# A change to a kernel

A Trainium2 kernel in raw Bass. Each change is traced through the code before it is run; then its result is given, and at the end why.

## The inputs

The reference program's inputs, by name, type and shape:

~~~text
x: float32 [32, 128, 128]
ctx_1024: float32 [32, 128, 128]
L0_xattn_Wi_w: float32 [8, 384]
L0_xattn_Wi_b: float32 [8]
L0_xattn_Wf_w: float32 [8, 384]
L0_xattn_Wf_b: float32 [8]
L0_xattn_gn_w: float32 [128]
L0_xattn_gn_b: float32 [128]
L0_ffn_gate_w: float32 [128, 8]
L0_ffn_w1: float32 [8, 128, 512]
L0_ffn_w2: float32 [8, 512, 128]
L1_xattn_w_q: float32 [128, 1024]
L1_xattn_w_k: float32 [128, 1024]
L1_xattn_w_v: float32 [128, 1024]
L1_xattn_w_o: float32 [1024, 128]
L1_ffn_Win: float32 [128, 64]
L1_ffn_bin_: float32 [64]
L1_ffn_W1: float32 [64, 16]
L1_ffn_b1: float32 [64, 16]
L1_ffn_W2: float32 [64, 16]
L1_ffn_b2: float32 [64]
L1_ffn_Wout: float32 [64, 128]
L1_ffn_bout: float32 [128]
~~~

## The kernel

This version passes the check below. Parts that the changes do not touch are left out, as marked.

~~~python
from contextlib import ExitStack
import concourse.bass as bass
from concourse import mybir
F32 = mybir.dt.float32
F32R = mybir.dt.float32r
BF16 = mybir.dt.bfloat16
U32 = mybir.dt.uint32
ALU = mybir.AluOpType
ACT = mybir.ActivationFunctionType
AX = mybir.AxisListType.X
P = 128
G = 4
T = G * P
H0, D0 = 8, 16
E0, F0 = 8, 512
FC = F0 // P
NU = E0 * FC
H1, D1 = 16, 64
HQ = 4
NK = (H1 // HQ) * G
# ... lines 21 to 28 stand in the diff
    def __init__(self, base, off=0):
        self.base, self.off = base, off
    def count(self, per, n):
# ... lines 32 to 38 left out
        self.sem, self.per = sem, per
    def at(self, g, n=None):
        v = g.count(self.per, self.per if n is None else n)
        return max(v, 0) if isinstance(v, int) else v
# ... lines 43 to 53 left out
def build(nc, x, ctx_in, Wi_w, Wi_b, Wf_w, Wf_b, gn_w, gn_b, gate_w, w1, w2, w_q, w_k, w_v, w_o,
# ... lines 55 to 59 left out
    with ExitStack() as es:
        def sb(name, shape, dt=F32):
            return es.enter_context(nc.sbuf_tensor(name, shape, dt))
# ... lines 63 to 74 stand in the diff
        sel = sb("sel", [ROW2 * 2, 8, P], F32R)
        headmask = sb("headmask", [P, H0])
        expert_no = sb("expert_no", [P, G, E0])
# ... lines 78 to 88 left out
        w1h, w1l = sb("w1h", [P, E0, F0], F32R), sb("w1l", [P, E0, F0], F32R)
        w2h, w2l = sb("w2h", [P, NU, P], F32R), sb("w2l", [P, NU, P], F32R)
        wqk_h, wqk_l = sb("wqk_h", [P, H1, P], F32R), sb("wqk_l", [P, H1, P], F32R)
        wvo_h, wvo_l = sb("wvo_h", [P, H1, P], F32R), sb("wvo_l", [P, H1, P], F32R)
        f_in = sb("f_in", [P, MI * P])
# ... lines 94 to 98 left out
        xhT, cT = sb("xhT", [P, G, P]), sb("cT", [P, G, P])
# ... lines 100 to 103 left out
        mhl = sb("mhl", [ROW2 * 2, G, P], F32R)
        acol, emd = sb("acol", [P, G, H0]), sb("emd", [P, G, H0])
        work = sb("work", [P, 5632])
        qm = work[:, 0:2048].rearrange("p (n h i) -> p n h i", n=2, h=H0)
        ex = work[:, 2048:3072].rearrange("p (n h i) -> p n h i", n=2, h=4)
        pr = work[:, 3072:4608].rearrange("p (n h i) -> p n h i", n=3, h=HQ)
# ... lines 110 to 119 left out
        x2h, x2l = sb("x2h", [P, T], F32R), sb("x2l", [P, T], F32R)
# ... lines 121 to 130 left out
        uh = sb("uh", [P, HQ, T], F32R)
        ul = sb("ul", [P, HQ, T], F32R)
        cA = sb("cA", [P, G, P])
        cTh, cTl = sb("cTh", [P, G, P], F32R), sb("cTl", [P, G, P], F32R)
# ... lines 135 to 137 left out
        pm = sb("pm", [P, 3, 3, HQ])
        xh4T = work[:, 3072:3584]
        fh = work[:, 4608:5632].rearrange("p (n t) -> p n t", n=2)
# ... lines 141 to 169 left out
        d_done, e_added, e_exp = sig("d_done", 2 * G), sig("e_added", 2 * G), sig("e_exp", 2 * G)
        s_done, c_done, h_done = sig("s_done", 2 * G), sig("c_done", 2 * G), sig("h_done", 2 * G)
# ... lines 172 to 181 left out
        up_done, hh_ready, hl_ready = sig("up_done", NU), sig("hh_ready", NU), sig("hl_ready", NU)
        down_done, ymul = sig("down_done", NU), sig("ymul", E0)
        yadd, y_turned, x2_ready = sig("yadd", E0 - 1), sig("y_turned", 1), sig("x2_ready", 1)
        ca_turned, cth_ready, ctl_ready = sig("ca_turned", 1), sig("cth_ready", 1), sig("ctl_ready", 1)
        xh3_ready, xh3_turned = sig("xh3_ready", 1), sig("xh3_turned", 1)
        x3h_ready, x3l_ready = sig("x3h_ready", 1), sig("x3l_ready", 1)
        u_done, uh_ready, ul_ready = sig("u_done", H1), sig("uh_ready", H1), sig("ul_ready", H1)
        v_done, v_ready = sig("v_done", NK), sig("v_ready", NK)
        a_done, a_max, p_sub, p_exp = sig("a_done", NK), sig("a_max", NK), sig("p_sub", NK), sig("p_exp", NK)
# ... lines 191 to 194 left out
        fu_done, fh_ready, fd_done = sig("fu_done", MI), sig("fh_ready", MI), sig("fd_done", MI)
# ... lines 196 to 280 left out
        def _(pool):
# ... lines 282 to 333 left out
            def head_rstd(g, part):
                if part == 0:
                    pool.wait_ge(ln_var[4].sem, ln_var[4].at(g))
                    gp.tensor_tensor(rstd[4][:], sm[:, 5, :], eps_col[:], ALU.add).then_inc(pool_ln[4].sem, 1)
                    pool.wait_ge(pool_ln[4].sem, pool_ln[4].at(g))
                r = rstd[4][:, 8 * part:8 * part + 8]
                gp.tensor_tensor(r, r, neg_half[:, 0:8], ALU.pow).then_inc(ln_rstd[4].sem, 1)
            hb = hn[:].rearrange("p (b h) d -> p b (h d)", b=G)
            row = lambda t: t[:, :].unsqueeze(1).to_broadcast([P, G, P])
# ... lines 343 to 358 left out
            def experts(g, more):
                n = g.shift(1)
                if more:
# ... lines 362 to 364 left out
                if more:
                    masked_queries(n, 1)
                for e in range(2, E0):
                    expert_sum(g, e)
                    if more and e in (3, 4):
                        masked_queries(n, e - 1)
            def attention(g, more):
                n = g.shift(1)
                rsqrt(2, g, mv[2][:, :, 1])
                for k in range(NK):
                    pool.wait_ge(r_ready.sem, r_ready.at(g, k + 1))
                    gp.tensor_tensor(pr[:, k % 3], pr[:, k % 3],
# ... lines 377 to 390 stand in the diff
                pool.wait_ge(stored.sem, stored.at(g.shift(-1)))
                gp.tensor_tensor(x3b[:], x3[:], f_last[:, :].unsqueeze(1).to_broadcast([P, G, P]),
                                 ALU.add).then_inc(x3b_ready.sem, 1)
            def body(g, more, prev):
                experts(g, more)
                attention(g, more)
            def prologue():
# ... lines 398 to 401 left out
                for part in range(4):
                    head_rstd(g, part)
# ... lines 404 to 408 left out
        def _(act):
            sc = nc.scalar
            act.preload_act_table_set("natural_log_exp_and_others")
            def setup():
                act.wait_ge(set_pe, 1)
                sc.activation(wgx[:], TB[:, 0:64], ACT.Copy)
                sc.activation(wgc[:], TB[:, 64:128], ACT.Copy).then_inc(set_act, 1)
                n_pe, n_act = 1, 1
                for w in range(3):
                    for half in range(2):
# ... lines 419 to 421 left out
                        sc.activation(dst, UP[half][:, :], ACT.Copy).then_inc(set_act, 1)
# ... lines 423 to 426 left out
                    for q in range(4):
# ... lines 428 to 430 left out
                        sc.activation(dst, YB[q % 2][:, :].rearrange("p (i d) -> p i d", i=4),
                                      ACT.Copy, scale=scale).then_inc(set_act, 1)
                for e in range(2 * E0):
                    act.wait_ge(stage_in[e % 2], 16 * (e // 2 + 1))
                    hi = w1h[:, e // 2, :] if e % 2 == 0 else w2h[:, FC * (e // 2):FC * (e // 2) + FC, :].rearrange("p c d -> p (c d)")
                    sc.activation(hi, stage[:, e % 2, :], ACT.Copy).then_inc(stage_hi, 1)
            flat = lambda t: t[:].rearrange("p b d -> p (b d)")
            def queries(g):
                act.wait_ge(xh1_turned.sem, xh1_turned.at(g))
                act.wait_ge(s_done.sem, s_done.at(g.shift(-1)))
                sc.activation(flat(xhT), TB[:, :], ACT.Copy).then_inc(xhT_ready.sem, 1)
            def contexts(g):
                act.wait_ge(c_turned.sem, c_turned.at(g))
                act.wait_ge(h_done.sem, h_done.at(g.shift(-1)))
                sc.activation(flat(cT), TB[:, :], ACT.Copy).then_inc(cT_ready.sem, 1)
                sc.activation(caug[:, :, :, 0:D0], c0[:, :, :].rearrange("p b (h d) -> p b h d", h=H0),
                              ACT.Copy).then_inc(caug_ready.sem, 1)
            def gates(g):
# ... lines 449 to 452 left out
                sc.activation(irow[:], TB[0:H0, :], ACT.Identity, bias=gbias[0:H0, :]).then_inc(gates_read.sem, 1)
            def softplus(g):
                act.wait_ge(act_gates.sem, act_gates.at(g, 1))
                sc.activation(trow[:], frow[:], ACT.Abs).then_inc(act_gates.sem, 1)
                act.wait_ge(act_gates.sem, act_gates.at(g, 2))
                sc.activation(trow[:], trow[:], ACT.Exp, scale=-1.0).then_inc(act_gates.sem, 1)
                act.wait_ge(act_gates.sem, act_gates.at(g, 3))
                sc.activation(trow[:], trow[:], ACT.Ln, bias=1.0).then_inc(softplus_ready.sem, 1)
            def columns(g):
                act.wait_ge(acat_turned.sem, acat_turned.at(g))
                act.wait_ge(x1_ready.sem, x1_ready.at(g.shift(-1)))
                tb = TB[:, :].rearrange("p (b r) -> p b r", b=G)
                sc.activation(acol[:], tb[:, :, 0:H0], ACT.Copy)
                sc.activation(emd[:], tb[:, :, ROW2:ROW2 + H0], ACT.Exp, scale=-1.0).then_inc(acol_ready.sem, 1)
            def decayed(g, k):
                act.wait_ge(e_added.sem, e_added.at(g, k + 1))
                sc.activation(ex[:, k % 2], ex[:, k % 2], ACT.Exp).then_inc(e_exp.sem, 1)
            def head_outputs(g, b):
                act.wait_ge(h_done.sem, h_done.at(g, 2 * b + 2))
                sc.activation(hs[:, H0 * b:H0 * b + H0, :].rearrange("p h d -> p (h d)"),
                              HB[:, 0:H0 * (D0 + 1)], ACT.Copy).then_inc(hs_ready.sem, 1)
            def tokens2(g):
                act.wait_ge(xh2_turned.sem, xh2_turned.at(g))
                sc.activation(flat(xh2T), TB[:, :], ACT.Copy).then_inc(xh2T_ready.sem, 1)
            def logits(g):
                act.wait_ge(logits_done.sem, logits_done.at(g))
                sc.activation(logit[:].rearrange("p b e -> p (b e)"), TB[:, 0:G * E0], ACT.Copy).then_inc(logits_read.sem, 1)
            def top_weight(g):
                act.wait_ge(top_diff.sem, top_diff.at(g))
                sc.activation(pe12[:, 1, :], pe12[:, 0, :], ACT.Exp).then_inc(top_exp.sem, 1)
            def tokens4(g):
                act.wait_ge(xh4_turned.sem, xh4_turned.at(g))
                sc.activation(xh4T, TB[:, :], ACT.Copy).then_inc(xh4T_ready.sem, 1)
            def mlp_inner(g, c):
# ... lines 487 to 493 stand in the diff
                for u in range(NU):
                    e = u // FC
                    if u % FC == 0:
# ... lines 497 to 499 left out
                        else:
                            act.wait_ge(ymul.sem, ymul.at(g.shift(-1)))
                        sc.activation(cb[:, e % 2, :], TB[:, :], ACT.Copy).then_inc(cb_ready.sem, 1)
# ... lines 503 to 509 stand in the diff
                        if MLP_AT <= u < MLP_AT + MI:
                            mlp_inner(p, u - MLP_AT)
                    if more:
                        if u == 6:
                            queries(n)
                        elif u == 7:
                            contexts(n)
                        elif u == 9:
                            gates(n)
                        elif u == 10:
# ... lines 520 to 527 stand in the diff
                        act.wait_ge(ca_turned.sem, ca_turned.at(g))
# ... lines 529 to 538 stand in the diff
                        act.wait_ge(pv_done.sem, pv_done.at(g, k - 1))
                    sc.activation(pts[:, k % 2].rearrange("p h i -> p (h i)"), PTB[k % 2][:, :],
                                  ACT.Copy).then_inc(pts_ready.sem, 1)
                def values(k):
                    act.wait_ge(v_done.sem, v_done.at(g, k + 1))
                    if k >= 2:
# ... lines 545 to 573 stand in the diff
                attention(g, more)
            def prologue():
                setup()
# ... lines 577 to 582 left out
                for k in range(2 * G + 1):
                    if k < 2 * G:
                        decayed(g, k)
                    if k >= 2 and k % 2 == 0:
                        head_outputs(g, k // 2 - 1)
# ... lines 588 to 596 left out
        def _(dve):
# ... lines 598 to 600 left out
            def setup():
                dve.wait_ge(set_pool, 3)
                v.tensor_copy(sel[:], selw)
                v.tensor_copy(ident_bf[:], ident[:]).then_inc(fold_in, 1)
# ... lines 605 to 607 left out
                for w in range(3):
# ... lines 609 to 613 left out
                    for q in range(4):
# ... lines 615 to 617 left out
                        v.scalar_tensor_tensor(view(lo), YB[q % 2][:, :].rearrange("p (i d) -> p i d", i=4), scale,
                                               view(hi), ALU.mult, ALU.subtract).then_inc(set_dve, 1)
                for e in range(2 * E0):
# ... lines 621 to 625 left out
                    v.tensor_tensor(lo, stage[:, e % 2, :], hi, ALU.subtract).then_inc(stage_lo, 1)
                dve.wait_ge(ffn_in, 16 * 25)
                v.tensor_copy(b2_rep, b2_col.to_broadcast([64, P])).then_inc(ffn_fold, 1)
# ... lines 629 to 637 left out
                v.tensor_tensor(f_last[:], TB[:, 0:P], bout_row, ALU.add).then_inc(ffn_fold, 1)
            flat = lambda t: t[:].rearrange("p b d -> p (b d)")
            def moments(i, g, src):
                ch = ln_chain[i]
                ch.begin(g)
                for b in range(G):
                    last = v.bn_stats(stats[:, b, :], src[:, b, :])
                ch.link(last)
                v.memset(spare[:, :], 0.0)
                for b in range(G):
                    last = v.bn_aggr(mv[i][:, b, :], stats[:, b, :])
                last.then_inc(ln_var[i].sem, 1)
            def normalise(i, g, src, dst, ready):
                dve.wait_ge(ln_rstd[i].sem, ln_rstd[i].at(g))
                for b in range(G):
                    last = v.tensor_scalar(dst[:, b, :], src[:, b, :], mv[i][:, b, 0:1],
                                           rstd[i][:, b:b + 1], ALU.subtract, ALU.mult)
                last.then_inc(ready.sem, 1)
# ... lines 656 to 661 left out
            def gate_rows(g, part):
                if part == 0:
# ... lines 664 to 666 left out
                    rows.link(v.scalar_tensor_tensor(trow[:], frow[:], 0.0, trow[:], ALU.min, ALU.subtract))
                    rows.link(v.tensor_tensor_scan(frow[:], keep[:], trow[:], 0.0, ALU.mult, ALU.add))
                elif part == 1:
                    rows.link(v.tensor_tensor(acat[0:H0, :], irow[:], frow[:], ALU.subtract))
                    rows.link(v.tensor_tensor_scan(trow[:], drop[:], acat[0:H0, :], 0.0, ALU.add, ALU.max))
                    v.tensor_tensor(acat[ROW2:ROW2 + H0, :], frow[:], trow[:], ALU.add).then_inc(acat_ready.sem, 1)
                else:
                    dve.wait_ge(d_done.sem, d_done.at(g.shift(-1)))
                    mh = flat(mhl)
                    rows.link(v.tensor_scalar(mh[0:H0, :], trow[:], -1.0, None, ALU.mult))
                    rows.link(v.scalar_tensor_tensor(mh[ROW2:ROW2 + H0, :], trow[:], -1.0, mh[0:H0, :],
                                                     ALU.mult, ALU.subtract))
                    rows.end()
            def decay(g, k):
                b, hf = k // 2, k % 2
                if k == 0:
# ... lines 683 to 695 stand in the diff
                wide = lambda ap: ap.unsqueeze(2).to_broadcast([P, R, D0])
                if part == 0:
                    dve.wait_ge(hs_ready.sem, hs_ready.at(g))
                    gn.begin(g)
                    gn.link(v.scalar_tensor_tensor(sm[:, 0, :], hs[:, :, D0], -1.0, hs[:, :, D0], ALU.mult, ALU.max))
                    gn.link(v.tensor_tensor(sm[:, 0, :], sm[:, 0, :], emd[:].rearrange("p b h -> p (b h)"), ALU.max))
                    gn.link(v.tensor_scalar(sm[:, 1, :], sm[:, 0, :], 1e-6, None, ALU.add))
                    gn.link(v.reciprocal(sm[:, 2, :], sm[:, 1, :]))
                    gn.link(v.tensor_tensor(hn[:], hs[:, :, 0:D0], wide(sm[:, 2, :]), ALU.mult))
                elif part == 1:
                    gn.link(v.reduce_sum(sm[:, 3, :], hn[:], AX))
                    gn.link(v.scalar_tensor_tensor(hn[:], wide(sm[:, 3, :]), -1.0 / D0, hn[:], ALU.mult, ALU.add))
                elif part == 2:
                    gn.link(v.tensor_tensor(hq[:], hn[:], hn[:], ALU.mult))
                    gn.link(v.reduce_sum(sm[:, 4, :], hq[:], AX))
                    v.tensor_scalar(sm[:, 5, :], sm[:, 4, :], 1.0 / D0, None, ALU.mult).then_inc(ln_var[4].sem, 1)
                    gn.end()
                else:
                    dve.wait_ge(ln_rstd[4].sem, ln_rstd[4].at(g))
                    v.tensor_tensor(hn[:], hn[:], wide(rstd[4][:, :]), ALU.mult).then_inc(hn_scaled.sem, 1)
# ... lines 716 to 721 left out
            def split_tokens(g):
                dve.wait_ge(xh2T_ready.sem, xh2T_ready.at(g))
                dve.wait_ge(up_done.sem, up_done.at(g.shift(-1)))
                v.tensor_copy(x2h[:], flat(xh2T)).then_inc(dve_split.sem, 1)
                dve.wait_ge(dve_split.sem, dve_split.at(g))
                v.tensor_tensor(x2l[:], flat(xh2T), x2h[:], ALU.subtract).then_inc(x2hl_ready.sem, 1)
            def choose(g, part):
                wide2 = lambda ap: ap.unsqueeze(2).to_broadcast([P, G, E0])
                if part == 0:
# ... lines 731 to 733 left out
                    for b in range(G):
                        last = v.max(top[:, b, :], logit[:, b, :])
                    tp.link(last)
                    v.memset(spare[:, :], 0.0)
                    v.tensor_tensor(pe12[:, 0, :], top[:, :, 1], top[:, :, 0], ALU.subtract).then_inc(top_diff.sem, 1)
                    for b in range(G):
                        last = v.max_index(topi[:, b, :], top[:, b, :], logit[:, b, :])
# ... lines 741 to 754 left out
            def expert_rows(g):
                dve.wait_ge(comb_turned.sem, comb_turned.at(g))
                dve.wait_ge(cb_done.sem, cb_done.at(g.shift(-1)))
                v.tensor_copy(chl[0:E0, :], TB[0:E0, :]).then_inc(dve_chl.sem, 1)
                dve.wait_ge(dve_chl.sem, dve_chl.at(g))
                v.tensor_tensor(chl[ROW2:ROW2 + E0, :], TB[0:E0, :], chl[0:E0, :],
                                ALU.subtract).then_inc(chl_ready.sem, 1)
# ... lines 762 to 764 left out
            def result(g):
                dve.wait_ge(fd_done.sem, fd_done.at(g))
                dve.wait_ge(x3b_ready.sem, x3b_ready.at(g))
                v.tensor_tensor(flat(res), HB[:, :], flat(x3b), ALU.add).then_inc(res_ready.sem, 1)
            def experts(g, more, prev):
                n, p = g.shift(1), g.shift(-1)
                def scale_out(e):
                    dve.wait_ge(down_done.sem, down_done.at(g, FC * e + FC))
                    dve.wait_ge(cb_ready.sem, cb_ready.at(g, e + 1))
                    if e == 0:
                        dve.wait_ge(y_turned.sem, y_turned.at(g.shift(-1)))
                        dst = flat(yacc)
# ... lines 777 to 780 left out
                            dve.wait_ge(yadd.sem, yadd.at(g.shift(-1)))
                        dst = ytmp[:, e % 2, :]
# ... lines 783 to 791 stand in the diff
                            normalise3(p)
                        elif u == MLP_AT + MI + 1:
                            result(p)
                    if more:
                        if u == 2:
                            moments0(n)
                        elif u == 4:
                            normalise0(n)
                        elif 11 <= u <= 13:
                            gate_rows(n, u - 11)
                        if u - 1 in UNIT_AT:
                            weigh(n, UNIT_AT.index(u - 1))
                        if u in UNIT_AT:
                            decay(n, UNIT_AT.index(u))
                    if u == 30:
                        dve.wait_ge(cth_ready.sem, cth_ready.at(g))
                        v.tensor_tensor(flat(cTl), TB[:, :], flat(cTh), ALU.subtract).then_inc(ctl_ready.sem, 1)
# ... lines 809 to 826 stand in the diff
                    dve.wait_ge(p_exp.sem, p_exp.at(g, k + 1))
# ... lines 828 to 865 stand in the diff
                dve.wait_ge(x3_ready.sem, x3_ready.at(g))
                moments(3, g, x3)
            def body(g, more, prev):
                experts(g, more, prev)
                attention(g, more)
            def prologue():
                setup()
                g = Group(0)
                moments0(g)
# ... lines 875 to 884 stand in the diff
                moments1(g)
                normalise1(g)
# ... lines 887 to 895 left out
        def _(pe):
            def split(o, lh, ll, rh, rl, start, stop):
                pe.matmul(o, lh, rh, start=start, stop=False)
                pe.matmul(o, lh, rl, start=False, stop=False)
                return pe.matmul(o, ll, rh, start=False, stop=stop)
            def turn(src, signal):
                for b in range(G):
                    last = pe.transpose(TB[:, P * b:P * b + P], src[:, b, :], ident[:])
                last.then_inc(signal.sem, 1)
            def setup():
                pe.wait_ge(fold_in, 2)
                pe.transpose(TB[:, 0:64], wg[:, 0:P], ident[0:64, 0:64])
                pe.transpose(TB[:, 64:128], wg[:, P:2 * P], ident[0:64, 0:64]).then_inc(set_pe, 1)
                n_act = 1
                for w in range(3):
                    pe.wait_ge(proj_in, 16 * (2 if w < 2 else 4))
                    for half in range(2):
                        if w:
                            pe.wait_ge(set_act, n_act - 1 + half if w == 1 else n_act)
                        for i in range(4):
                            c = 4 * half + i
                            col = 1024 * (w % 2) + P * c
                            last = pe.transpose(UP[half][:, P * i:P * i + P], wqk_s[:, col:col + P], ident[:])
                        last.then_inc(set_pe, 1)
# ... lines 920 to 923 left out
                    for q in range(4):
# ... lines 925 to 928 left out
                        for i in range(4):
# ... lines 930 to 936 left out
                            last = pe.matmul(YB[par][:, P * i:P * i + P], lhs, rhs, start=True, stop=True)
                        last.then_inc(set_pe, 1)
                    n_act += 4
                pe.wait_ge(ffn_fold, 1)
                pe.matmul(TB[:, 0:P], b2_rep, wout_s, start=True, stop=True).then_inc(ffn_pe, 1)
                pe.wait_ge(ffn_fold, 3)
            flat = lambda t: t[:].rearrange("p b d -> p (b d)")
            def gates(g):
                pe.wait_ge(cT_ready.sem, cT_ready.at(g))
                pe.matmul(TB[0:64, :], wgx[:], flat(xhT), start=True, stop=False)
                pe.matmul(TB[0:64, :], wgc[:], flat(cT), start=False, stop=True).then_inc(gates_done.sem, 1)
            def turn_rows(g):
                pe.wait_ge(acat_ready.sem, acat_ready.at(g))
                for b in range(G):
                    last = pe.transpose(TB[:, P * b:P * b + P], acat[:, P * b:P * b + P], ident[:])
# ... lines 952 to 971 stand in the diff
                pe.wait_ge(c_done.sem, c_done.at(g, k + 1))
                pe.wait_ge(caug_ready.sem, caug_ready.at(g))
                if hf == 0:
                    pe.wait_ge(hs_ready.sem, hs_ready.at(g, b))
                for i in range(4):
                    h = 4 * hf + i
                    last = pe.matmul(HB[:, h * (D0 + 1):(h + 1) * (D0 + 1)], ex[:, k % 2, i, :],
                                     caug[:, b, h, :], start=True, stop=True)
                last.then_inc(h_done.sem, 1)
            def logits(g):
                pe.wait_ge(xh2T_ready.sem, xh2T_ready.at(g))
                for b in range(G):
                    last = pe.matmul(TB[:, E0 * b:E0 * b + E0], xh2T[:, b, :], wgate[:], start=True, stop=True)
                last.then_inc(logits_done.sem, 1)
            def turn_choice(g):
                pe.wait_ge(logits_read.sem, logits_read.at(g))
                pe.wait_ge(comb_ready.sem, comb_ready.at(g))
                for b in range(G):
                    last = pe.transpose(TB[0:E0, P * b:P * b + P], comb[:, 2, b, :], ident[:])
                last.then_inc(comb_turned.sem, 1)
# ... lines 992 to 1000 stand in the diff
                for b in range(G):
                    last = pe.matmul(HB[:, P * b:P * b + P], fh[:, c % 2, P * b:P * b + P], f_out[:, c, :],
                                     start=(c == 0 and b == 0), stop=(c == MI - 1), skip_group_check=True)
                last.then_inc(fd_done.sem, 1)
            def experts(g, more, prev):
                n, p = g.shift(1), g.shift(-1)
                pe.wait_ge(x2hl_ready.sem, x2hl_ready.at(g))
                def spread(e):
# ... lines 1009 to 1014 left out
                    if more and e == 2:
                        pe.wait_ge(cT_ready.sem, cT_ready.at(n))
                    elif more and e == 3:
                        pe.wait_ge(gates_read.sem, gates_read.at(n))
                        pe.wait_ge(act_gates.sem, act_gates.at(n, 1))
                    elif more and e == 4:
                        pe.wait_ge(acol_ready.sem, acol_ready.at(n))
                    pe.matmul(TB[:, :], sel[:, e, :], chl[:, :], start=True, stop=True).then_inc(cb_done.sem, 1)
                def up(u):
# ... lines 1024 to 1033 stand in the diff
                    pe.wait_ge(hl_ready.sem, hl_ready.at(g, u + 1))
                    if c == 0 and e >= 2:
# ... lines 1036 to 1046 stand in the diff
                            pe.wait_ge(cb_ready.sem, cb_ready.at(g, 1))
                            turn(xg, xh4_turned)
                        if MLP_AT <= u < MLP_AT + MI:
# ... lines 1050 to 1052 left out
                    if more:
# ... lines 1054 to 1057 left out
                        elif u == 7:
# ... lines 1059 to 1061 left out
                        elif u == 9:
                            pe.wait_ge(cb_ready.sem, cb_ready.at(g, 3))
                            gates(n)
                        elif u == 15:
                            pe.wait_ge(cb_ready.sem, cb_ready.at(g, 4))
                            turn_rows(n)
                        if u in UNIT_AT:
                            k = UNIT_AT.index(u)
                            if k == 0 and prev:
# ... lines 1071 to 1098 stand in the diff
                        pe.wait_ge(x3l_ready.sem, x3l_ready.at(g))
                    if b == 0:
                        pe.wait_ge(ul_ready.sem, ul_ready.at(g, HQ * (q + 1)))
                    if k == 1:
                        pe.wait_ge(ymul.sem, ymul.at(g))
                    if k >= 2:
                        pe.wait_ge(p_sub.sem, p_sub.at(g, k - 1))
                    cols = slice(P * b, P * b + P)
                    split(YB[k % 2][:, :].rearrange("p (h j) -> p h j", h=HQ), x3h[:, b, :], x3l[:, b, :],
                          uh[:, :, cols], ul[:, :, cols], True, True).then_inc(a_done.sem, 1)
                def values(k):
# ... lines 1110 to 1118 stand in the diff
                def turn_probs(k):
                    pe.wait_ge(p_ready.sem, p_ready.at(g, k + 1))
                    if k >= 2:
                        pe.wait_ge(pts_ready.sem, pts_ready.at(g, k - 1))
                    for i in range(HQ):
                        last = pe.transpose(PTB[k % 2][:, P * i:P * i + P], pr[:, k % 3, i, :], ident[:])
                    last.then_inc(pt_done.sem, 1)
                def weighted(k):
                    q, b = k // G, k % G
                    if k == 0 and more:
                        pe.wait_ge(hs_ready.sem, hs_ready.at(n))
                    elif k == 0 and prev:
                        pe.wait_ge(res_ready.sem, res_ready.at(g.shift(-1)))
                    pe.wait_ge(pts_ready.sem, pts_ready.at(g, k + 1))
                    pe.wait_ge(v_ready.sem, v_ready.at(g, k + 1))
                    for i in range(HQ):
                        last = pe.matmul(HB[:, P * b:P * b + P], pts[:, k % 2, i, :], vv[:, k % 2, i, :],
# ... lines 1136 to 1167 stand in the diff
                attention(g, more, prev)
            def prologue():
                setup()
# ... lines 1171 to 1180 left out
                for k in range(2 * G + 1):
                    if k < 2 * G:
                        decay(g, k)
                        scores0(g, k)
                    if k >= 1:
                        outputs(g, k - 1)
# ... lines 1187 to 1219 left out
~~~

## The check

Each version is built for the chip and then run in the instruction-level simulator with its race detector on. The run must end, and the outputs must be finite and agree with the reference within bounds. A version can fail by a data race, a semaphore race, a deadlock, NaN or inf, wrong values, a read of memory that it has not written, or a refusal by the build. The simulator fills memory that was never written with NaN and refuses most reads of bytes that still belong to an earlier tile. The race detector takes semaphore waits and drains, with what follows from them, as order. Queue order serves between TensorE's matmuls and transposes, except in the row-tile case below; on another engine it does not order a compute instruction's write after an earlier compute instruction's read, whatever the distance. It also counts as data races, when nothing orders them, two engines on one PSUM bank and 32-partition quadrant, reads included; two matmuls from different row tiles of one tiling mode into one bank and quadrant; and two Pool instructions in which different Q7 cores both read or both write the same 16 partitions, the cores being counted from each operand's start partition. A wait on an engine's compute instruction covers its earlier compute instructions. Most reads of SBUF or PSUM bytes last written under another tensor's name are refused, padding included.

## Change 1, to the kernel above

~~~diff
--- before.py
+++ after.py
@@ -21,8 +21,9 @@
 MI = 8
 ROW2 = 32
 BIG = 1e30
-UNIT_AT = [17, 19, 21, 22, 24, 26, 28, 29]
-HS_AT = {22: 0, 25: 1, 29: 2}
+UNIT_AT = [16, 18, 20, 22, 24, 26]
+LAG = 3
+HS_AT = {21: 0, 25: 1}
 MLP_AT = 5
 EPS = 1e-5
 class Group:
@@ -63,12 +64,12 @@
         def sig(name, per):
             return Signal(es.enter_context(nc.semaphore(name)), per)
         bank = [es.enter_context(nc.psum_tensor(f"bank{i}", [P, T], F32)) for i in range(8)]
-        UP = bank[0:2]
-        YB = bank[2:4]
-        TB = bank[4]
-        DB, SB = bank[5], bank[6]
+        UP = bank[0:3]
+        YB = bank[3:5]
+        TB = bank[5]
+        XB = bank[6]
         HB = bank[7]
-        PTB = [DB, SB]
+        PTB = [XB, UP[2]]
         ident = sb("ident", [P, P])
         ident_bf = sb("ident_bf", [P, P], BF16)
         causal = sb("causal", [P, P], BF16)
@@ -377,14 +378,14 @@
                                      pm[:, k % 3, 2, :].unsqueeze(2).to_broadcast([P, HQ, P]),
                                      ALU.mult).then_inc(p_ready.sem, 1)
                     if more:
-                        if k in (2, 3):
-                            head_rstd(n, 2 * (k - 2))
-                            head_rstd(n, 2 * (k - 2) + 1)
-                        elif k == 4:
+                        if k in (4, 5):
+                            head_rstd(n, 2 * (k - 4))
+                            head_rstd(n, 2 * (k - 4) + 1)
+                        elif k == 6:
                             affine(n)
-                        elif k == 5:
+                        elif k == 7:
                             residual0(n)
-                        elif k == 6:
+                        elif k == 8:
                             rsqrt(1, n, mv[1][:, :, 1])
                 rsqrt(3, g, mv[3][:, :, 1])
                 pool.wait_ge(x3_ready.sem, x3_ready.at(g))
@@ -487,7 +488,7 @@
                 act.wait_ge(fu_done.sem, fu_done.at(g, c + 1))
                 if c >= 2:
                     act.wait_ge(fd_done.sem, fd_done.at(g, c - 1))
-                sc.activation(fh[:, c % 2, :], PTB[c % 2][:, :], ACT.Relu,
+                sc.activation(fh[:, c % 2, :], XB[:, :], ACT.Relu,
                               bias=f_bias[:, c:c + 1]).then_inc(fh_ready.sem, 1)
             def experts(g, more, prev):
                 n, p = g.shift(1), g.shift(-1)
@@ -503,7 +504,7 @@
                     act.wait_ge(up_done.sem, up_done.at(g, u + 1))
                     if u >= 4:
                         act.wait_ge(down_done.sem, down_done.at(g, u - 3))
-                    sc.activation(uh[:, u % 4, :], UP[u % 2][:, :], ACT.Relu).then_inc(hh_ready.sem, 1)
+                    sc.activation(uh[:, u % 4, :], UP[u % 3][:, :], ACT.Relu).then_inc(hh_ready.sem, 1)
                     if prev:
                         if u == 3:
                             tokens4(p)
@@ -520,8 +521,8 @@
                             softplus(n)
                         elif u == 15:
                             columns(n)
-                        if u in UNIT_AT:
-                            decayed(n, UNIT_AT.index(u))
+                        if u - 1 in UNIT_AT:
+                            decayed(n, UNIT_AT.index(u - 1))
                         if u in HS_AT:
                             head_outputs(n, HS_AT[u])
                     if u == 30:
@@ -529,10 +530,9 @@
                         sc.activation(flat(cTh), TB[:, :], ACT.Copy).then_inc(cth_ready.sem, 1)
             def attention(g, more):
                 n = g.shift(1)
-                def key_side(q):
-                    for h in range(HQ * q, HQ * q + HQ):
-                        act.wait_ge(u_done.sem, u_done.at(g, h + 1))
-                        sc.activation(uh[:, h % HQ, :], UP[h % 2][:, :], ACT.Copy).then_inc(uh_ready.sem, 1)
+                def key_side(h):
+                    act.wait_ge(u_done.sem, u_done.at(g, h + 1))
+                    sc.activation(uh[:, h % HQ, :], UP[(h + 1) % 2][:, :], ACT.Copy).then_inc(uh_ready.sem, 1)
                 def turned(k):
                     act.wait_ge(pt_done.sem, pt_done.at(g, k + 1))
                     if k >= 2:
@@ -545,29 +545,40 @@
                         act.wait_ge(pv_done.sem, pv_done.at(g, k - 1))
                     sc.activation(vv[:, k % 2].rearrange("p h i -> p (h i)"), UP[1][:, :],
                                   ACT.Copy).then_inc(v_ready.sem, 1)
+                for h in range(HQ):
+                    key_side(h)
                 if more:
-                    head_outputs(n, G - 1)
-                key_side(0)
+                    head_outputs(n, 2)
                 values(0)
+                if more:
+                    decayed(n, 6)
                 values(1)
                 act.wait_ge(xh3_turned.sem, xh3_turned.at(g))
                 sc.activation(flat(x3h), TB[:, :], ACT.Copy).then_inc(x3h_ready.sem, 1)
-                for k in range(NK + 2):
-                    if k >= 2:
-                        turned(k - 2)
+                if more:
+                    decayed(n, 7)
+                for k in range(NK + LAG):
+                    next_q = k % HQ == HQ - 1 and k < NK - 1
+                    if next_q:
+                        key_side(k + 1)
+                    if k >= LAG:
+                        turned(k - LAG)
                     if k < NK:
                         act.wait_ge(p_sub.sem, p_sub.at(g, k + 1))
                         sc.activation(pr[:, k % 3], pr[:, k % 3], ACT.Exp).then_inc(p_exp.sem, 1)
-                    if k % HQ == HQ - 1 and k < NK - 1:
-                        key_side(k // HQ + 1)
-                    if 2 <= k < NK:
-                        values(k)
+                    if next_q:
+                        for h in range(k + 2, k + 1 + HQ):
+                            key_side(h)
+                    if 2 <= k - 1 < NK:
+                        values(k - 1)
                     if more:
-                        if k == 9:
+                        if k == 1:
+                            head_outputs(n, 3)
+                        elif k == 11:
                             tokens2(n)
-                        elif k == 10:
+                        elif k == 12:
                             logits(n)
-                        elif k == 11:
+                        elif k == 13:
                             top_weight(n)
             def body(g, more, prev):
                 experts(g, more, prev)
@@ -683,13 +694,13 @@
                     dve.wait_ge(acol_ready.sem, acol_ready.at(g))
                 dve.wait_ge(d_done.sem, d_done.at(g, k + 1))
                 dve.wait_ge(h_done.sem, h_done.at(g, k - 1))
-                v.tensor_tensor(ex[:, k % 2], DB[:, :].rearrange("p (h i) -> p h i", h=4),
+                v.tensor_tensor(ex[:, k % 2], XB[:, :].rearrange("p (h i) -> p h i", h=4),
                                 acol[:, b, 4 * hf:4 * hf + 4].unsqueeze(2).to_broadcast([P, 4, P]),
                                 ALU.add).then_inc(e_added.sem, 1)
             def weigh(g, k):
                 dve.wait_ge(s_done.sem, s_done.at(g, k + 1))
                 dve.wait_ge(e_exp.sem, e_exp.at(g, k + 1))
-                v.tensor_tensor(ex[:, k % 2], SB[:, :].rearrange("p (h i) -> p h i", h=4),
+                v.tensor_tensor(ex[:, k % 2], XB[:, :].rearrange("p (h i) -> p h i", h=4),
                                 ex[:, k % 2], ALU.mult).then_inc(c_done.sem, 1)
             def head_norm(g, part):
                 R = G * H0
@@ -783,9 +794,9 @@
                     v.tensor_tensor(dst, YB[e % 2][:, :], cb[:, e % 2, :], ALU.mult).then_inc(ymul.sem, 1)
                 for u in range(NU):
                     dve.wait_ge(hh_ready.sem, hh_ready.at(g, u + 1))
-                    v.scalar_tensor_tensor(ul[:, u % 4, :], UP[u % 2][:, :], 0.0, uh[:, u % 4, :],
+                    v.scalar_tensor_tensor(ul[:, u % 4, :], UP[u % 3][:, :], 0.0, uh[:, u % 4, :],
                                            ALU.max, ALU.subtract).then_inc(hl_ready.sem, 1)
-                    if u % FC == 2 and u > FC:
+                    if u % FC == FC - 1 and u > FC:
                         scale_out(u // FC - 1)
                     if prev:
                         if u == 1:
@@ -809,18 +820,17 @@
                 scale_out(E0 - 1)
             def attention(g, more):
                 n = g.shift(1)
-                def key_side(q):
-                    for h in range(HQ * q, HQ * q + HQ):
-                        dve.wait_ge(uh_ready.sem, uh_ready.at(g, h + 1))
-                        v.tensor_tensor(ul[:, h % HQ, :], UP[h % 2][:, :], uh[:, h % HQ, :],
-                                        ALU.subtract).then_inc(ul_ready.sem, 1)
+                def key_side(h):
+                    dve.wait_ge(uh_ready.sem, uh_ready.at(g, h + 1))
+                    v.tensor_tensor(ul[:, h % HQ, :], UP[(h + 1) % 2][:, :], uh[:, h % HQ, :],
+                                    ALU.subtract).then_inc(ul_ready.sem, 1)
                 def row_max(k):
                     s = YB[k % 2][:, :].rearrange("p (h j) -> p h j", h=HQ)
                     dve.wait_ge(a_done.sem, a_done.at(g, k + 1))
+                    v.reduce_max(pm[:, k % 3, 0, :], s, AX).then_inc(a_max.sem, 1)
+                    dve.wait_ge(a_max.sem, a_max.at(g, k + 1))
                     if k >= 3:
                         dve.wait_ge(pt_done.sem, pt_done.at(g, k - 2))
-                    v.reduce_max(pm[:, k % 3, 0, :], s, AX).then_inc(a_max.sem, 1)
-                    dve.wait_ge(a_max.sem, a_max.at(g, k + 1))
                     v.tensor_tensor(pr[:, k % 3], s, pm[:, k % 3, 0, :].unsqueeze(2).to_broadcast([P, HQ, P]),
                                     ALU.subtract).then_inc(p_sub.sem, 1)
                 def row_sum(k):
@@ -828,38 +838,51 @@
                     v.reduce_sum(pm[:, k % 3, 1, :], pr[:, k % 3], AX).then_inc(p_sum.sem, 1)
                     dve.wait_ge(p_sum.sem, p_sum.at(g, k + 1))
                     v.reciprocal(pm[:, k % 3, 2, :], pm[:, k % 3, 1, :]).then_inc(r_ready.sem, 1)
-                key_side(0)
+                for h in range(HQ):
+                    key_side(h)
                 dve.wait_ge(y_turned.sem, y_turned.at(g))
                 v.tensor_tensor(flat(x2), TB[:, :], flat(x1), ALU.add).then_inc(x2_ready.sem, 1)
                 dve.wait_ge(x2_ready.sem, x2_ready.at(g))
                 moments(2, g, x2)
+                if more:
+                    decay(n, 6)
                 dve.wait_ge(xh4_turned.sem, xh4_turned.at(g.shift(-1)))
                 normalise(2, g, x2, xg, xh3_ready)
+                if more:
+                    weigh(n, 6)
                 dve.wait_ge(x3h_ready.sem, x3h_ready.at(g))
                 v.tensor_tensor(flat(x3l), TB[:, :], flat(x3h), ALU.subtract).then_inc(x3l_ready.sem, 1)
+                if more:
+                    decay(n, 7)
                 for k in range(NK + 1):
+                    next_q = k % HQ == HQ - 1 and k < NK - 1
                     if k < NK:
                         row_max(k)
+                    if next_q:
+                        key_side(k + 1)
                     if k >= 1:
                         row_sum(k - 1)
-                    if k % HQ == HQ - 1 and k < NK - 1:
-                        key_side(k // HQ + 1)
+                    if next_q:
+                        for h in range(k + 2, k + 1 + HQ):
+                            key_side(h)
                     if more:
-                        if k <= 2:
-                            head_norm(n, k)
-                        elif k == 5:
+                        if k == 0:
+                            weigh(n, 7)
+                        elif 2 <= k <= 4:
+                            head_norm(n, k - 2)
+                        elif k == 7:
                             head_norm(n, 3)
-                        elif k == 7:
+                        elif k == 9:
                             moments1(n)
-                        elif k == 8:
+                        elif k == 10:
                             normalise1(n)
-                        elif k == 10:
+                        elif k == 12:
                             split_tokens(n)
-                        elif k == 11:
+                        elif k == 13:
                             choose(n, 0)
-                        elif k == 12:
+                        elif k == 14:
                             choose(n, 1)
-                        elif k == 14:
+                        elif k == 16:
                             expert_rows(n)
                 dve.wait_ge(pv_done.sem, pv_done.at(g))
                 v.tensor_tensor(flat(x3), HB[:, :], flat(x2), ALU.add).then_inc(x3_ready.sem, 1)
@@ -875,10 +898,8 @@
                 normalise0(g)
                 for part in range(3):
                     gate_rows(g, part)
-                decay(g, 0)
                 for k in range(2 * G):
-                    if k + 1 < 2 * G:
-                        decay(g, k + 1)
+                    decay(g, k)
                     weigh(g, k)
                 for part in range(4):
                     head_norm(g, part)
@@ -952,20 +973,20 @@
                 last.then_inc(acat_turned.sem, 1)
             def decay(g, k):
                 b, hf = k // 2, k % 2
-                pe.wait_ge(e_added.sem, e_added.at(g, k))
+                pe.wait_ge(c_done.sem, c_done.at(g, k))
                 if k == 0:
                     pe.wait_ge(dve_rows.sem, dve_rows.at(g))
-                pe.matmul(DB[:, :], ident_bf[:], causal[:, :].unsqueeze(1).to_broadcast([P, 4, P]),
+                pe.matmul(XB[:, :], ident_bf[:], causal[:, :].unsqueeze(1).to_broadcast([P, 4, P]),
                           start=True, stop=True)
                 for i in range(4):
-                    last = pe.matmul(DB[:, P * i:P * i + P], sel[:, 4 * hf + i, :], mhl[:, b, :],
+                    last = pe.matmul(XB[:, P * i:P * i + P], sel[:, 4 * hf + i, :], mhl[:, b, :],
                                      start=False, stop=True, skip_group_check=True)
                 last.then_inc(d_done.sem, 1)
             def scores0(g, k):
                 b, hf = k // 2, k % 2
-                pe.wait_ge(c_done.sem, c_done.at(g, k))
+                pe.wait_ge(e_added.sem, e_added.at(g, k + 1))
                 pe.wait_ge(qm_ready.sem, qm_ready.at(g, b + 1))
-                pe.matmul(SB[:, :], cT[:, b, :], qm[:, b % 2, 4 * hf:4 * hf + 4, :].rearrange("p h i -> p (h i)"),
+                pe.matmul(XB[:, :], cT[:, b, :], qm[:, b % 2, 4 * hf:4 * hf + 4, :].rearrange("p h i -> p (h i)"),
                           start=True, stop=True).then_inc(s_done.sem, 1)
             def outputs(g, k):
                 b, hf = k // 2, k % 2
@@ -992,9 +1013,9 @@
             def inner(g, c):
                 if c == 0:
                     pe.wait_ge(xh4T_ready.sem, xh4T_ready.at(g))
-                if c >= 2:
-                    pe.wait_ge(fh_ready.sem, fh_ready.at(g, c - 1))
-                pe.matmul(PTB[c % 2][:, :], f_in[:, P * c:P * c + P], xh4T, start=True,
+                if c:
+                    pe.wait_ge(fh_ready.sem, fh_ready.at(g, c))
+                pe.matmul(XB[:, :], f_in[:, P * c:P * c + P], xh4T, start=True,
                           stop=True).then_inc(fu_done.sem, 1)
             def outer(g, c):
                 pe.wait_ge(fh_ready.sem, fh_ready.at(g, c + 1))
@@ -1024,10 +1045,10 @@
                     e, c = u // FC, u % FC
                     if c == 0:
                         spread(e)
-                    if u >= 2:
-                        pe.wait_ge(hl_ready.sem, hl_ready.at(g, u - 1))
+                    if u >= 3:
+                        pe.wait_ge(hl_ready.sem, hl_ready.at(g, u - 2))
                     cols = slice(P * c, P * c + P)
-                    split(UP[u % 2][:, :], w1h[:, e, cols], w1l[:, e, cols], x2h[:], x2l[:],
+                    split(UP[u % 3][:, :], w1h[:, e, cols], w1l[:, e, cols], x2h[:], x2l[:],
                           True, True).then_inc(up_done.sem, 1)
                 def down(u):
                     e, c = u // FC, u % FC
@@ -1036,11 +1057,11 @@
                         pe.wait_ge(ymul.sem, ymul.at(g, e - 1))
                     split(YB[e % 2][:, :], w2h[:, u, :], w2l[:, u, :], uh[:, u % 4, :], ul[:, u % 4, :],
                           c == 0, c == FC - 1).then_inc(down_done.sem, 1)
-                for u in range(NU + 2):
+                for u in range(NU + 3):
                     if u < NU:
                         up(u)
-                    if u >= 2:
-                        down(u - 2)
+                    if u >= 3:
+                        down(u - 3)
                     if prev:
                         if u == 3:
                             pe.wait_ge(xh4_ready.sem, xh4_ready.at(p))
@@ -1071,28 +1092,26 @@
                                 pe.wait_ge(fh_ready.sem, fh_ready.at(p))
                                 pe.wait_ge(res_ready.sem, res_ready.at(p))
                             decay(n, k)
-                            scores0(n, k)
                             if k:
                                 outputs(n, k - 1)
-                        elif u == 31:
-                            outputs(n, 2 * G - 1)
+                        if u - 1 in UNIT_AT:
+                            scores0(n, UNIT_AT.index(u - 1))
                     if u == 30:
                         pe.wait_ge(ca_in.sem, ca_in.at(g))
                         pe.wait_ge(cb_ready.sem, cb_ready.at(g, E0))
                         turn(cA, ca_turned)
             def attention(g, more, prev):
                 n = g.shift(1)
-                def key_side(q):
-                    for h in range(HQ * q, HQ * q + HQ):
-                        if h == 0:
-                            pe.wait_ge(ctl_ready.sem, ctl_ready.at(g))
-                            pe.wait_ge(hl_ready.sem, hl_ready.at(g))
-                        elif h >= 2:
-                            pe.wait_ge(ul_ready.sem, ul_ready.at(g, h - 1))
-                        if q and h % HQ == 1:
-                            pe.wait_ge(v_ready.sem, v_ready.at(g, HQ * q - 1))
-                        split(UP[h % 2][:, :], wqk_h[:, h, :], wqk_l[:, h, :], flat(cTh), flat(cTl),
-                              True, True).then_inc(u_done.sem, 1)
+                def key_side(h):
+                    if h == 0:
+                        pe.wait_ge(ctl_ready.sem, ctl_ready.at(g))
+                        pe.wait_ge(hl_ready.sem, hl_ready.at(g))
+                    elif h >= 2:
+                        pe.wait_ge(ul_ready.sem, ul_ready.at(g, h - 1))
+                    if h and h % HQ == 0:
+                        pe.wait_ge(v_ready.sem, v_ready.at(g, h - 2))
+                    split(UP[(h + 1) % 2][:, :], wqk_h[:, h, :], wqk_l[:, h, :], flat(cTh), flat(cTl),
+                          True, True).then_inc(u_done.sem, 1)
                 def scores(k):
                     q, b = k // G, k % G
                     if k == 0:
@@ -1110,9 +1129,10 @@
                     q, b = k // G, k % G
                     if k:
                         pe.wait_ge(v_ready.sem, v_ready.at(g, k))
-                    if k == 0 or k % HQ == HQ - 1 and k < NK - 1:
-                        heads = HQ if k == 0 else HQ * (k // HQ + 2)
-                        pe.wait_ge(ul_ready.sem, ul_ready.at(g, heads))
+                    if k == 0:
+                        pe.wait_ge(ul_ready.sem, ul_ready.at(g, HQ - 1))
+                    elif k % HQ == 2 and k < NK - 2:
+                        pe.wait_ge(ul_ready.sem, ul_ready.at(g, HQ * (q + 2) - 1))
                     cols = slice(HQ * q, HQ * q + HQ)
                     split(UP[1][:, :].rearrange("p (h j) -> p h j", h=HQ), cTh[:, b, :], cTl[:, b, :],
                           wvo_h[:, cols, :], wvo_l[:, cols, :], True, True).then_inc(v_done.sem, 1)
@@ -1136,32 +1156,53 @@
                                          start=(k == 0 and i == 0), stop=(q == 3 and i == HQ - 1),
                                          skip_group_check=True)
                     last.then_inc(pv_done.sem, 1)
-                key_side(0)
+                for h in range(HQ):
+                    key_side(h)
                 pe.wait_ge(yadd.sem, yadd.at(g))
                 turn(yacc, y_turned)
+                if more:
+                    decay(n, 6)
+                    outputs(n, 5)
                 values(0)
+                if more:
+                    scores0(n, 6)
                 values(1)
                 pe.wait_ge(x2_ready.sem, x2_ready.at(g))
                 pe.wait_ge(xh3_ready.sem, xh3_ready.at(g))
                 turn(xg, xh3_turned)
-                for k in range(NK + 2):
-                    if k >= 2:
-                        turn_probs(k - 2)
-                    if k < NK:
+                if more:
+                    decay(n, 7)
+                    outputs(n, 6)
+                for k in range(NK + LAG):
+                    next_q = k % HQ == HQ - 1 and k < NK - 1
+                    if k < NK and k % HQ:
                         scores(k)
-                    if k % HQ == HQ - 1 and k < NK - 1:
-                        key_side(k // HQ + 1)
-                    if k >= 2:
-                        weighted(k - 2)
-                    if 2 <= k < NK:
-                        values(k)
+                    if next_q:
+                        key_side(k + 1)
+                    if k >= LAG:
+                        turn_probs(k - LAG)
+                    if k < NK and k % HQ == 0:
+                        scores(k)
+                    if next_q:
+                        key_side(k + 2)
+                        key_side(k + 3)
+                    if k >= LAG:
+                        weighted(k - LAG)
+                    if next_q:
+                        key_side(k + 4)
+                    if 2 <= k - 1 < NK:
+                        values(k - 1)
                     if more:
-                        if k == 9:
+                        if k == 0:
+                            scores0(n, 7)
+                        elif k == 1:
+                            outputs(n, 7)
+                        elif k == 11:
                             pe.wait_ge(xh2_ready.sem, xh2_ready.at(n))
                             turn(xh, xh2_turned)
-                        elif k == 10:
+                        elif k == 12:
                             logits(n)
-                        elif k == 13:
+                        elif k == 15:
                             turn_choice(n)
             def body(g, more, prev):
                 experts(g, more, prev)
~~~

### Trace

1. Diff in order.
 - Constants: `UNIT_AT` has six entries, new `LAG = 3`, `HS_AT` {21: 0, 25: 1}.
 - Banks: `UP` 0-2, `YB` 3-4, `TB` 5, `XB` 6, `HB` 7; `PTB = [XB, UP[2]]`.
 - Pool: next-group work moves to k = 4..8.
 - ACT: MLP reads `XB`; experts read `UP[u % 3]`; `decayed` moves one trip later; attention is reordered, with `key_side` per head on `UP[(h + 1) % 2]`.
 - DVE: decay and weigh read `XB`; `scale_out` moves to `u % FC == FC - 1`; `row_max` waits for `pt_done` later; units 6, 7 sit in attention.
 - PE: decay waits `c_done`, scores0 waits `e_added`; `inner` uses one bank; `up` uses three; `down` lags three; attention is reordered.

2. Bank count: 3+2+1+1+1 = 8, so every bank is named once. `PTB[0]` shares `XB` and `PTB[1]` shares `UP[2]`; these are the aliases to order.

3. Does one bank serve both decay and scores? PE decay(k) waits `c_done.at(g, k)`, the reader weigh(k-1). scores0(k) waits `e_added.at(g, k + 1)`, the reader decay(k). DVE weigh waits `s_done` k+1. The bank alternates strictly. In `ex[:, k % 2]`, DVE decay(k) waits `h_done` k-1, which is outputs(k-2), the last reader of the slot.

4. Prologue: PE does decay(0), scores0(0), decay(1), scores0(1), outputs(0). DVE does decay(0), weigh(0), decay(1), weigh(1). decay(2) needs `h_done` 1, issued in PE trip 1. At k=3, outputs(2) needs `hs_ready` 1. ACT issues that in trip 2 after `h_done` 2, from PE trip 2. No cycle.

5. Experts units: unit 0 at u=16 has PE decay, DVE decay. At u=17: PE scores0(0), ACT decayed(0), DVE weigh(0). PE u=18 waits `c_done` 1, which needs `hh_ready` 18 from up(17), already issued. Middle: outputs(2) at u=22 needs `hs_ready` 1, from ACT u=21 with `h_done` 2 from PE u=20. Outputs(4) at u=26 needs `hs_ready` 2, from ACT u=25 with `h_done` 4 from u=24. Unit 5 ends at u=27. The start at 16 needs `acol_ready`, given at ACT u=15 after turn_rows at PE u=15; spread(4) waits for it too.

6. Up and down: up(u) waits `hl_ready` u-2, the DVE reader of u-3, which itself followed ACT. up(3) on bank 0 waits for count 1. down(u-3) runs in trip u, and ACT at u needs down(u-4), issued in trip u-1. The last trip, 34, does down(31).

7. Can the later `scale_out` block? At u=7 it handles e=0 and needs `down_done` 4, from PE trip 6. The last in-loop call, u=31, handles e=6 and needs 28, PE trip 30. down(8) in trip 11 needs `ymul` 1, already due at DVE u=7. It closes.

8. MLP: inner(c) waits `fh_ready` c, the ACT read of the same bank for c-1. Inner(0) follows the earlier attention, whose last weighted(15) waited `pts_ready` 16, covering turned(14) on `XB`. The decay at u=16 waits `fh_ready` and `res_ready` of p.

9. Head of attention. PE: key_side 0..3, turn yacc, decay6, outputs5, values0, scores0(6), values1, turn xg, decay7, outputs6. ACT: key_side 0..3, head_outputs(2), values0, decayed6, values1, x3h, decayed7. DVE: key_side 0..3, x2, moments, decay6, normalise, weigh6, x3l, decay7. outputs5 needs `c_done` 6 from u=27. outputs6 needs `hs_ready` 3 and `c_done` 7. scores0(6) needs `e_added` 7, whose only attention predecessor is x2 from `y_turned`. No wait points backwards.

10. UP banks in attention. key_side(0) to `UP[1]` waits for all of `hl_ready`, which also frees `UP[2]`. Heads 0, 2 use bank 1; 1, 3 use bank 0. values(0) waits `ul_ready` 3, covering head 2. At k=3, key_side(4) to `UP[1]` waits `ul_ready` 3 and `v_ready` 2; values(0), (1) are the only ones issued. At k=7, head 8 waits `v_ready` 6 with values(5) issued in trip 6. values(2) waits `ul_ready` 7, head 6; values(10) waits 15, head 14. Head 5 on bank 0 waits `ul_ready` 4, covering head 3. All reuse is guarded.

11. uh/ul reuse: ACT key_side(4) waits `u_done` 5. PE issues scores(3) before key_side(4), and the Trainium skill's tensor engine page says matmuls start and complete in program order, so head slot 0 is no longer read. scores(4) waits `ul_ready` 8.

12. Does LAG 3 with three `pr` slots lock? DVE row_max(3) needs `pt_done` 1. PE trip 3 does scores(3), key_side(4) on `ul_ready` 3, then turn_probs(0), needing only `p_ready` 1. ACT exp(3) follows turned(0), and key_side(5) follows it. PE key_side(6) needs `ul_ready` 5, after DVE row_sum(2) on exp(2). Trip 4: turn_probs(1) precedes scores(4). Last: values(15) in trip 16, weighted(15) in trip 18, range 19. It runs out.

13. row_max now writes `pm[:, k % 3, 0, :]` before the `pt_done` wait. Is its old reader, the subtract of k-3, done? DVE queue order is no cover, but row_sum(k-3) waited `p_exp` k-2, which ACT gives after `p_sub` k-2. Slot 2 is read by Pool, and row_sum(k) writes it after `pt_done` k-2, which followed `p_ready`.

14. Two-slot `vv` and `pts`: values(k) on ACT waits `pv_done` k-1; PE trip 3 issues weighted(0) before values(2). turned(k) waits `pv_done` k-1, weighted(k-2). turn_probs(k) waits `pts_ready` k-1. turn_probs(0) on `XB` follows outputs(7), which waited `c_done` 8 for weigh(7).

15. Next-group chain: DVE weigh7 at 0, outputs7 at PE 1, head_outputs(3) at ACT 1, head_norm at DVE 2..4. Pool's head_rstd at 4, 5 needs `r_ready` 6, from DVE 6, before head_norm(3) at 7. Residual at Pool 7 needs `r_ready` 8, DVE trip 8, before moments1 at 9. rsqrt(1) precedes normalise1 at 10. turn(xh) 11, logits 12, choose 13/14, turn_choice 15, expert_rows 16, the last DVE trip. weighted(0) waits `hs_ready` of n before taking `HB`.

16. `qm` and `ex` now live into attention. The printed views of `work` are disjoint: 0-2048, 2048-3072, 3072-4608, 4608-5632. The declarations of `pts` and `vv` are left out, as is Pool's wait in masked_queries; nothing printed contradicts them.

17. No fault was found. The riskiest new access is turn_probs(0) into `XB` while next-group units run; `pe.wait_ge(c_done.sem, c_done.at(g, k + 1))` in outputs(7) closes it. The remaining risk is an unseen alias of `work`. The forecast is a pass.

Verdict before the run: it passes the check (chance of passing: 84 in 100).

### Result

The version passed the check.

## Why change 1 passed

A near version deadlocked:

~~~text
DeadlockException: Deadlock detected!
simulate(): machine quiescent with 36 timeline(s) still parked — deadlock:
  core 0 I-123: parked on SemWait { wait: SyncWait { sync_type: semaphore, id: 163, ant_name: Some("x1_ready"), wait_mode: sem_ge_imm, wait_value: Some(1), wait_reg: None }, receive_overhead_ns: 0 }
  core 0 I-1965: parked on SemWait { wait: SyncWait { sync_type: semaphore, id: 153, ant_name: Some("d_done"), wait_mode: sem_ge_imm, wait_value: Some(2), wait_reg: None }, receive_overhead_ns: 11 }
[cut]
~~~

From that version to this one:

~~~diff
--- before.py
+++ after.py
@@ -899,8 +899,6 @@
                 for part in range(3):
                     gate_rows(g, part)
-                decay(g, 0)
                 for k in range(2 * G):
-                    if k + 1 < 2 * G:
-                        decay(g, k + 1)
+                    decay(g, k)
                     weigh(g, k)
                 for part in range(4):
~~~

The easiest place to break is the prologue, because decay and score products now share `XB`. PE `decay` waits `c_done.at(g, k)`, so the second decay matmul may not start until DVE `weigh(g, 0)` has read the first scores. DVE therefore has to run `decay(g, k)` and then `weigh(g, k)`, as the new loop does. PE `scores0` waits `e_added.at(g, k + 1)`, which completes the strict alternation decay, add, scores, weigh.

The near version kept the old look-ahead. After `decay(g, 0)`, the first trip issued `decay(g, k + 1)` before `weigh(g, k)`. DVE stood at `d_done.at(g, 2)`. PE gives that count only after `c_done` 1, and that comes from the `weigh(g, 0)` queued behind the waiting DVE instruction.

The message prints exactly this wait: `d_done`, `wait_value: Some(2)`. The wait on `x1_ready` for 1 is likely downstream. The two-instruction cycle follows from the code, since the visible message does not show PE's wait.

The old order was safe in the kernel before the change. `DB` and `SB` were separate banks, and PE `decay` waited `e_added.at(g, k)`, which for k = 1 DVE `decay(g, 0)` alone supplies. The deciding rule comes from the code's waits and from each engine issuing its stream in order.

On a chip. No chip run of this version is shown, and a pass in the simulator leaves that open.

The trace in hindsight. The forecast was right. Steps 3 and 4 decided it: they traced the alternation on `XB` and the new prologue order.

Step 9, "whose only attention predecessor is x2": DVE `key_side` 0..3 and `moments(2, g, x2)` also precede decay 6.

Step 12, "needs `ul_ready` 5, after DVE row_sum(2)": count 5 comes from `key_side(4)`, issued before `row_sum(2)`. Count 6, needed by `key_side(7)`, follows it.

Step 16, "The printed views of `work` are disjoint": `xh4T` is 3072:3584, inside `pr` at 3072:4608. DVE `result(p)` waits all of `fd_done` before attention writes `pr`.

Step 16 also rested on left-out declarations of `pts` and `vv` and Pool's left-out wait. The pass settles the doubt about an unseen alias for this check only.

To carry over. When two products that had separate PSUM banks are merged into one and the producer's wait moves to the later reader, check that every consumer loop, the prologue included, no longer issues the next wait ahead of the read that frees the bank.
